# A change to a kernel

A Trainium2 kernel in raw Bass. Each change is traced through the code before it is run; then its result is given, and at the end why.

## The inputs

From the reference program:

~~~python
kernel_name = 'mk_seq_preln_d1_jaxref_r4_7b0c52'
~~~

The reference program's inputs, by name, type and shape:

~~~text
L0_attn_x: float32 [2, 2048, 256]
L0_attn_Wq: float32 [256, 256]
L0_attn_Wk: float32 [256, 256]
L0_attn_Wv: float32 [256, 256]
L0_attn_Wb: float32 [256, 4]
L0_attn_conv_q: float32 [256, 1, 4]
L0_attn_conv_k: float32 [256, 1, 4]
L0_attn_conv_v: float32 [256, 1, 4]
L0_attn_g: float32 [64]
L0_attn_Wo: float32 [256, 256]
L0_ffn_centroids: float32 [8, 256]
L0_ffn_routing_bias: float32 [8]
L0_ffn_Wfc_r: float32 [8, 1024, 256]
L0_ffn_Wproj_r: float32 [8, 256, 1024]
L0_ffn_Wfc_sh: float32 [2, 1024, 256]
L0_ffn_Wproj_sh: float32 [2, 256, 1024]
~~~

## The kernel

This version passes the check below. Parts that the changes do not touch are left out, as marked.

~~~python
from contextlib import ExitStack
import numpy as np
import concourse.bass as bass
from concourse import mybir
ALU = mybir.AluOpType
ACT = mybir.ActivationFunctionType
F32 = mybir.dt.float32
F16 = mybir.dt.float16
I32 = mybir.dt.int32
AX_X = mybir.AxisListType.X
P = 128
BATCH, SEQ, D = 2, 2048, 256
TOK = BATCH * SEQ
NH, HD = 4, 64
# ... lines 15 to 17 left out
DB = D // P
GRP = 512
GT = GRP // P
GROUPS = TOK // GRP
ROUNDS = GROUPS // BATCH
# ... lines 23 to 25 left out
FB = FF // P
N_SH, N_RT, TOPK = 2, 8, 2
SLOTS = N_SH + N_RT
PIECE = 1024
PIECES = 2 * DB * FF // PIECE
SH_PIECES = N_SH * PIECES
# ... lines 32 to 39 left out
XB = XT // P
X_TILES = TOK // XT
TTOK = TOK // P
R_TILES = TOK * TOPK // XT + N_RT - 1
IDX_COLS = R_TILES * XB
X_SCALE = 256.0
W_SCALE = 256.0
# ... lines 47 to 49 left out
FED = 7
FED_ROWS = [row_tile(n, 0) for n in range(FED)]
REST_ROWS = [row_tile(n, 1) for n in range(FED)] + [row_tile(n, h) for n in range(FED, GROUPS) for h in range(GRP // XT)]
EARLY = 5
FINAL = len(REST_ROWS) - EARLY
G_EARLY, G_ROUTED = FED, FED + EARLY
G_FINAL = G_ROUTED + R_TILES
U_EARLY, U_ROUTED = N_SH * FED, N_SH * (FED + EARLY)
U_FINAL = U_ROUTED + R_TILES
PEELED = 8
RANK_STEP = 2
# ... lines 61 to 67 stand in the diff
class Ring:
    def __init__(self, banks, fills, sem_full, sem_empty):
        self.banks, self.fills = banks, fills
        self.at = {name: i for i, (name, _) in enumerate(fills)}
        self.sem_full, self.sem_empty = sem_full, sem_empty
        self.count = {e: sum(o == e for _, o in fills) for e in sem_empty}
        self.rank = [sum(o == e for _, o in fills[:i]) for i, (_, e) in enumerate(fills)]
# ... lines 75 to 78 left out
    def empty(self, n, name):
        i = self.at[name]
        e = self.fills[i][1]
        return self.sem_empty[e], n * self.count[e] + self.rank[i] + 1
# ... lines 83 to 101 left out
TAIL_FILLS = (
# ... lines 103 to 106 left out
    + [(f"x2nT{d}", "act") for d in range(DB)]
    + [("logits", "dve")]
)
AHEAD_FILLS = [(f"xnT{d}", "dve") for d in range(DB)]
SLOTS_A = 16
DOWN_SLOTS = {1: (0, 0), 3: (0, 1), 5: (1, 0), 6: (1, 1)}
UP_SLOT = SLOTS_A - 4 * N_SH
class Tile:
    def __init__(self, g, rows=None, k=None, half=None):
        self.g, self.rows, self.k, self.half = g, rows, k, half
    @property
    def routed(self):
        return self.rows is None
# ... lines 120 to 123 left out
    def par(self):
        return self.k if self.half is not None else self.g % 2
    @property
    def turn(self):
        return self.g - G_EARLY
    @property
    def stores(self):
        return self.half if self.half is not None else self.g // 2
    def unit(self, e=0):
        if self.routed:
            return self.g + (U_ROUTED - G_ROUTED)
        if self.g < G_ROUTED:
            return N_SH * self.g + e
        return N_SH * (self.g - G_FINAL) + U_FINAL + e
    def unit_par(self, e=0):
        return (self.par + U_ROUTED - G_ROUTED) % 2 if self.routed else self.unit(e) % 2
    def shared(self):
        return self.g // 2 + 1 if self.g < G_ROUTED else (self.g - G_FINAL) // 2 + 1 + (
            sum(g % 2 == self.par for g in range(G_ROUTED)))
    def loaded(self):
        return self.shared() - sum(g % 2 == self.par for g in range(FED))
# ... lines 145 to 149 left out
    return Tile(G_ROUTED + i)
def looped_tile(k, j):
    g = G_ROUTED + j
# ... lines 153 to 159 stand in the diff
    base = N_SH * EARLY
    def step(k):
        if k + 1 < len(units):
            up(*units[k + 1])
# ... lines 164 to 173 stand in the diff
    with eng.Fori(PEELED // 2, PEELED // 2 + pairs) as k:
        for j in range(2):
            up(looped_tile(k, j + 1), 0)
            turn(looped_tile(k, j + 2))
            down(looped_tile(k, j), 0)
    for k in range(base + PEELED + 2 * pairs, len(units)):
        step(k)
ACCS, YROWS = 6, 8
PER_FINAL = XB * G_ROUTED // FINAL
ACC_TILES = [XB * r + c for r in FED_ROWS + REST_ROWS[:EARLY] for c in range(XB)]
# ... lines 184 to 187 left out
assert len(COMBOS) == TTOK
def token_tile(combo):
    return ACC_TILES[combo[1]] if combo[0] == "acc" else XB * REST_ROWS[EARLY + combo[1]] + combo[2]
def run_attention(front, back, tail, ahead, down=None, up=None, extra=None):
    for t in range(GROUPS + 4):
        for slot in range(SLOTS_A):
            for stage, n, last in ((back, t - 2, GROUPS), (tail, t - 3, GROUPS), (front, t - 1, GROUPS), (ahead, t, GROUPS),
                                   (down, t - 5, FED), (up, t - 4, FED)):
                if stage and 0 <= n < last:
                    stage(slot, n, n % BATCH)
# ... lines 198 to 209 stand in the diff
    with ctx:
        def sb(name, shape, dt=F32):
            return ctx.enter_context(nc.sbuf_tensor(name, shape, dt))
        def sem(name):
            return ctx.enter_context(nc.semaphore(name))
# ... lines 215 to 219 left out
        arena = W[:, N_SH * PIECES:, :, :].rearrange("p a b c -> p (a b c)").bitcast(F32)
# ... lines 221 to 233 left out
        wstage = sb("wstage", [P, 2, PIECE])
        logits = sb("logits", [P, TTOK, N_RT])
# ... lines 236 to 246 left out
        for tiles, shape, dt in ((xg, (XB, D), F32), (bt, (XB, D), F32), (yo, (XB, D), F32),
                                 (xs, (2, DB, XT), F16), (hs, (2, FB, XT), F16)):
            for _ in range(2):
                tile, late = carve(late_room[:], late, shape, dt)
                tiles.append(tile)
        assert late <= 8192
        at = TABLE_ROOM
        scr = {}
        for name, shape, dt in (("laneh", (TOPK * TTOK, P), F16), ("colh", (2, TOPK * TTOK, IDX_COLS), F16),
                                ("lanec", (P,), F32), ("colc", (IDX_COLS,), F32), ("tilec", (TTOK,), F32),
                                ("partc", (1,), F32), ("lanef", (TOPK, TTOK), F32), ("colf", (TOPK, TTOK), F32),
                                ("partrow", (IDX_COLS,), F32)):
            scr[name], at = carve(arena, at, shape, dt)
# ... lines 260 to 329 left out
        x2nT = oN
# ... lines 331 to 345 left out
        ps = ctx.enter_context(nc.psum_tensor("ps", [P, 8, 512], F32))
# ... lines 347 to 359 left out
        xnT_high = sem("xnT_high")
# ... lines 361 to 412 left out
        rw_in = [sem(f"rw_in{b}") for b in range(2)]
        rw_high = sem("rw_high")
        rw_low = sem("rw_low")
# ... lines 416 to 418 left out
        ranked = sem("ranked")
        picked = sem("picked")
        tops_ready = sem("tops_ready")
# ... lines 422 to 427 stand in the diff
        gath_copied = sem("gath_copied")
        acc_in = [sem(f"acc_in{b}") for b in range(ACCS)]
        y_in = [sem(f"y_in{b}") for b in range(YROWS)]
# ... lines 431 to 438 left out
        tl = Ring([ps[:, b, :] for b in (4, 7)], TAIL_FILLS, sem("tail_full"),
                  {"act": sem("tail_act"), "dve": sem("tail_dve")})
        ah = Ring([ps[:, 7, :]], AHEAD_FILLS, sem("ahead_full"), {"dve": sem("ahead_dve")})
        rank_bank = ps[:, 7, :]
        turn_bank = ps[:, 4, :]
        assert XB == 2 and SLOTS_A - UP_SLOT == 4 * N_SH
        def up_bank(n, c):
            return ps[:, 5 + c % 2, :] if isinstance(n, int) and n < U_EARLY else ps[:, c, :]
# ... lines 447 to 453 left out
        def piece(n, half):
            return W[:, n:n + 1, half, :]
        def weight(slot, k, half, cols):
            if isinstance(slot, int):
                return W[:, slot * PIECES + k, half, cols]
            return W[:, bass.ds(slot + k, 1), half, cols].rearrange("p a n -> p (a n)")
        def x_there(t):
            if t.routed:
                return x_gathered[t.par], 16 * XB * (t.half - G_ROUTED // 2 - (G_ROUTED % 2) * (1 - t.par) + 1 if t.half is not None
# ... lines 463 to 468 left out
        def settled(eng, s, value):
            eng.wait_ge(s, value)
            eng.sem_inc(passed, 1)
        block = ctx.enter_context(nc.Block())
        @block.sync
        def _(sp):
# ... lines 475 to 478 left out
            def load_shared_piece(p):
                if p >= 2:
                    sp.wait_ge(w_split, p - 1)
                sp.dma_start(wstage[:, p % 2, :], w_ffn[p:p + 1].rearrange("a p n -> p (a n)")).then_inc(w_in[p % 2], 16)
# ... lines 483 to 494 left out
            def load_base(t):
                if t.g >= 2:
                    before = t.g - 2 if t.g < G_FINAL + 2 else None
                    if t.g < G_ROUTED:
                        sp.wait_ge(y_out, N_SH * before + 1)
                    elif before is not None:
                        sp.wait_ge(y_out, U_ROUTED)
                    else:
                        sp.wait_ge(y_out, t.unit() - N_SH * 2 + 1)
                sp.dma_start(bt[t.par], rows_of(base_d, t.rows)).then_inc(base_in[t.par], 16)
            def load_tile(t):
                if t.turn >= 2:
                    sp.wait_ge(x_turned, t.turn - 1)
                sp.dma_start(xg[t.par], rows_of(x2n_d, t.rows)).then_inc(x_loaded[t.par], 16)
            def store_acc(t):
                sp.wait_ge(y_out, t.unit(N_SH - 1) + 1)
# ... lines 511 to 528 left out
            sp.wait_ge(xn_ready, GT * GROUPS)
# ... lines 530 to 532 left out
            sp.wait_ge(*tl.empty(GROUPS - 1, "logits"))
# ... lines 534 to 539 left out
            def load_piece(p):
                if p >= 2:
                    sp.wait_ge(rw_low, p - 1)
                else:
                    sp.wait_ge(w_split, SH_PIECES)
                src = w_ffn[SH_PIECES + p:SH_PIECES + p + 1].rearrange("a p n -> p (a n)")
                sp.dma_start(wstage[:, p % 2, :], src).then_inc(rw_in[p % 2], 16)
# ... lines 547 to 560 left out
            def store_routed(t):
                sp.wait_ge(y_out, t.unit() + 1)
# ... lines 563 to 581 left out
            for b in range(2):
                sp.wait_ge(y_stored[b], 16 * sum(g % 2 == b for g in range(G_ROUTED)))
            for a in range(ACCS):
                load_acc(a)
            for v in range(FINAL):
                if v + 2 < FINAL:
                    load_tile(final_tile(v + 2))
                for q in range(PER_FINAL):
                    a = PER_FINAL * v + q
                    sp.wait_ge(combined, TOPK * (COMBOS.index(("acc", a)) + 1))
# ... lines 592 to 599 left out
                sp.wait_ge(combined, TOPK * (COMBOS.index(("own", v, XB - 1)) + 1))
# ... lines 601 to 603 left out
            for b in range(2):
                sp.wait_ge(y_stored[b], 16 * sum(g % 2 == b for g in range(G_FINAL + FINAL)))
        @block.gpsimd
        def _(pool):
# ... lines 608 to 614 left out
            def front(slot, n, b):
# ... lines 616 to 618 left out
                if slot == 9:
                    pool.wait_ge(at_kept, n + 1)
                    if n:
                        pool.wait_ge(*bk.full(n - 1, f"Y{LEVELS - 1}"))
# ... lines 623 to 629 stand in the diff
            def back(slot, n, b):
                pass
            def tail(slot, n, b):
                if slot == 0:
                    pool.wait_ge(*tl.empty(n, f"ZK{DB - 1}"))
# ... lines 635 to 639 left out
                if slot == 5:
                    pool.wait_ge(*tl.empty(n, "oss"))
                    pool.tensor_tensor(oss, oss, minus_half[:, 0:GT * NH], ALU.pow).then_inc(o_rms, 1)
                if slot == 9:
                    pool.wait_ge(stats2, 3 * n + 3)
                    pool.tensor_tensor(rstd2, rstd2, minus_half[:, 0:GT], ALU.pow).then_inc(rstd2_ready, 1)
                if slot == 12:
# ... lines 647 to 653 stand in the diff
            def gather(t, c, rows):
                pool.indirect_dma_start(
                    out=xg[t.par][:, c], out_offset=None, in_=x2n_d,
                    in_offset=bass.IndirectOffsetOnAxis(ap=rows, axis=0)).then_inc(x_gathered[t.par], 16)
            def gather_static(i):
                t = routed_tile(i)
                pool.wait_ge(x_turned, t.turn - 1)
                for c in range(XB):
                    gather(t, c, idx[:, XB * i + c:XB * i + c + 1])
            def gather_looped(k, j):
                t = looped_tile(k, j)
                pool.wait_ge(x_turned, t.turn - 1)
                pool.tensor_copy(gath[:, j, :], idx[:, bass.ds(t.i * XB, XB)]).then_inc(gath_copied, 1)
# ... lines 667 to 672 stand in the diff
            pairs = (R_TILES - 2 - PEELED) // 2
            with pool.Fori(PEELED // 2, PEELED // 2 + pairs) as k:
                for j in range(2):
# ... lines 676 to 678 left out
            for b in range(2):
                pool.wait_ge(y_stored[b], 16 * sum(g % 2 == b for g in range(G_FINAL)))
            for k, combo in enumerate(COMBOS):
                if k >= YROWS:
                    pool.wait_ge(combined, TOPK * (k - YROWS + 1))
                t = token_tile(combo)
                for c in range(TOPK):
# ... lines 686 to 689 left out
        def _(act):
            act.wait_ge(consts_made, CONSTS_MADE)
            act.wait_ge(const_in, CONSTS_IN)
            for a in range(DB):
                act.activation(wp[:, 0, a], wp_stage[:, a], ACT.Copy, scale=W_SCALE).then_inc(wp_high, 1)
# ... lines 695 to 697 left out
            def front(slot, n, b):
# ... lines 699 to 706 left out
                def project(m):
                    act.wait_ge(*fr.full(n, f"proj{m}"))
                    act.activation(pre[:, m, TAPS - 1:], fr.bank(f"proj{m}"), ACT.Copy,
                                   scale=1.0 / (X_SCALE * W_SCALE)).then_inc(pre_ready, 1)
                    act.activation(conv_at(m, b), fr.bank(f"proj{m}"), ACT.Copy,
                                   scale=cw_down[:, m:m + 1]).then_inc(fr.empty(n, f"proj{m}")[0], 1)
                def gate(d):
                    act.wait_ge(*fr.full(n, f"proj{3 * DB + d}"))
                    act.activation(th[b][:, d], fr.bank(f"proj{3 * DB + d}"), ACT.Tanh,
                                   scale=0.5 / (X_SCALE * W_SCALE)).then_inc(fr.empty(n, f"proj{3 * DB + d}")[0], 1)
# ... lines 717 to 722 left out
                if slot == 1:
                    if n >= 2:
                        act.wait_ge(*tl.empty(n - 2, f"ZK{DB - 1}"))
# ... lines 726 to 774 left out
            def tail(slot, n, b):
                if slot == 1:
                    act.wait_ge(q_edges, n + 1)
                    for d in range(DB):
                        act.activation(qsqT[:, d], QT[b][:, d], ACT.Square, scale=EPS ** 0.5).then_inc(q_sq, 1)
                if slot == 3:
                    act.wait_ge(o_ready, n + 1)
                    for d in range(DB):
                        act.activation(osqT[:, d], oT[:, d], ACT.Square, scale=HD ** -0.5).then_inc(o_own_sq, 1)
                if slot == 6:
                    act.wait_ge(o_rms, n + 1)
                    act.copy(rms.rearrange("p k (h e) -> p (k h) e", h=NH),
                             oss.unsqueeze(2).to_broadcast([P, GT * NH, HD])).then_inc(rms_spread, 1)
                if slot == 11:
# ... lines 789 to 792 left out
                    for k in range(GT):
                        act.activation(x2n[:, k], xr[:, k], ACT.Identity, bias=nmr2[:, k:k + 1],
                                       scale=rstd2[:, k:k + 1]).then_inc(x2n_ready, 1)
                if slot == 13:
                    for d in range(DB):
                        put(tl, n, f"x2nT{d}", x2nT[:, d])
                if slot == 14 and n < FED:
                    act.wait_ge(*tl.empty(n, f"x2nT{DB - 1}"))
                    if n >= 2:
# ... lines 802 to 808 stand in the diff
                        act.wait_ge(*ah.full(n - 1, "xnT1"))
# ... lines 810 to 816 stand in the diff
            def gelu(n, c):
                act.wait_ge(up_done, 4 * n + c + 1)
                act.activation(up_bank(n, c), up_bank(n, c), ACT.Gelu,
                               scale=1.0 / (X_SCALE * W_SCALE)).then_inc(gelu_done, 1)
            def high(n, b, c):
                act.wait_ge(gelu_done, 4 * n + c + 1)
                act.activation(hs[b][:, 0, 2 * c:2 * c + 2].rearrange("p f t -> p (f t)"), up_bank(n, c),
                               ACT.Copy, scale=H_SCALE).then_inc(h_high, 1)
            def up_piece(slot, n, b):
                if slot >= UP_SLOT:
                    e, c = divmod(slot - UP_SLOT, 4)
                    u = N_SH * n + e
# ... lines 829 to 832 left out
            def split_piece(slot, t):
                for p in range(SH_PIECES):
                    if (slot, t) == SPLIT_AT[p]:
                        act.wait_ge(w_in[p % 2], 16 * (p // 2 + 1))
                        act.activation(piece(p, 0), wstage[:, p % 2:p % 2 + 1, :], ACT.Copy, scale=W_SCALE).then_inc(w_high, 1)
            run_attention(front, back, tail, ahead, up=up_piece, extra=split_piece)
            act.wait_ge(kept, 1)
            act.wait_ge(route_in, 16 * ROUTE_IN)
            act.activation(scr["sc"], logits[:], ACT.Sigmoid).then_inc(scored, 1)
            act.wait_ge(route, 1)
            act.activation(scr["bl"], scr["z"], ACT.Sigmoid).then_inc(scored, 1)
            def x_high_half(t):
                act.wait_ge(x_turned, t.turn + 1)
                act.wait_ge(up_done, 4 * (t.unit() - (1 if t.routed else N_SH)))
                act.activation(xs[t.par][:, 0].rearrange("p d t -> p (d t)"), turn_bank, ACT.Copy,
                               scale=X_SCALE).then_inc(x_high, 1)
            def unit(n, b):
                gelu(n, 0)
                act.wait_ge(down_done, n - 1)
                for c in range(1, 4):
                    gelu(n, c)
                    high(n, b, c - 1)
# ... lines 855 to 875 stand in the diff
            pe.wait_ge(const_in, CONSTS_IN)
            def fill(ring, n, name):
                if n or ring.at[name] >= len(ring.banks):
# ... lines 879 to 901 left out
            def front(slot, n, b):
# ... lines 903 to 909 left out
                if slot == 0:
                    if not n:
                        pe.wait_ge(wp_low, DB + 1)
                    for d in range(DB):
                        pe.wait_ge(*ah.empty(n, f"xnT{d}"))
# ... lines 915 to 966 left out
                            pe.wait_ge(*bk.empty(n, f"XT{s - 1}"))
                        by_tile(bk, n, f"Z{s}", lambda to, k: pe.matmul(to, XTr[:, k], Y[:, k], start=True, stop=True))
            def tail(slot, n, b):
# ... lines 970 to 977 stand in the diff
                    pe.wait_ge(qk_ready, 3 * (n // BATCH) + (3 if b else 1))
                    w = 1 if b == 0 else BATCH + 1
                    to = fill(tl, n, "corr")
# ... lines 981 to 983 left out
                    last.then_inc(tl.sem_full, 1)
                if slot == 5:
                    pe.wait_ge(o_sq, n + 1)
                    head_sums(fill(tl, n, "oss"), osqT).then_inc(tl.sem_full, 1)
                if slot == 7:
                    pe.wait_ge(rms_spread, n + 1)
                    for d in range(DB):
                        turn_back(tl, n, f"rms{d}", rms, d)
                if slot == 8:
                    pe.wait_ge(*tl.empty(n, f"rms{DB - 1}"))
                    pe.wait_ge(wo_scaled, DB)
                    for h in range(2):
                        to = fill(tl, n, f"attn{h}")
                        for k in range(2):
                            for d in range(DB):
                                last = pe.matmul(to[:, k * D:(k + 1) * D], oN[:, d, (2 * h + k) * P:(2 * h + k + 1) * P],
                                                 wo[:, d], start=(d == 0), stop=(d == DB - 1))
                        last.then_inc(tl.sem_full, 1)
# ... lines 1002 to 1007 stand in the diff
                        pe.wait_ge(*tl.empty(n, f"x2nT{d}"))
                    to = fill(tl, n, "logits")
                    for k in range(GT):
                        for d in range(DB):
                            last = pe.matmul(to[:, k * N_RT:(k + 1) * N_RT], x2nT[:, d, k * P:(k + 1) * P], cen[:, d],
# ... lines 1013 to 1022 stand in the diff
                for f in range(2):
                    cols = slice((2 * c + f) * P, (2 * c + f + 1) * P)
                    parts = [(d, hw, hx) for d in range(DB) for hw, hx in ((0, 0), (0, 1), (1, 0))]
# ... lines 1026 to 1029 left out
            def down_part(b, c, slot):
                parts = [(f, hh, hw) for f in range(FB) for hh, hw in ((0, 0), (0, 1), (1, 0))]
                for q, (f, hh, hw) in enumerate(parts):
                    cols = slice(f % 4 * D, (f % 4 + 1) * D)
# ... lines 1034 to 1036 left out
            def up_piece(slot, n, b):
                if slot >= UP_SLOT:
                    e, c = divmod(slot - UP_SLOT, 4)
                    u = N_SH * n + e
                    if slot == UP_SLOT:
                        if not n:
                            pe.wait_ge(w_split, SH_PIECES)
                        pe.wait_ge(fed_low, n + 1)
                    if e == 0 and c < 2 and n:
                        pe.wait_ge(y_out, N_SH * (n - 1) + c + 1)
# ... lines 1047 to 1049 left out
            def down_piece(slot, n, b):
                if slot in DOWN_SLOTS:
                    e, c = DOWN_SLOTS[slot]
                    if c == 0:
                        pe.wait_ge(h_low, 4 * N_SH * n + 4 + 3 + e)
# ... lines 1055 to 1057 left out
            run_attention(front, back, tail, ahead, down=down_piece, up=up_piece)
            def rank_rows():
                pe.wait_ge(mask_ready, 1)
                maskf = scr["mask"].rearrange("p t e -> p (t e)")
                pe.matmul(rank_bank[:, 0:TTOK * N_RT], scr["rc"][:, 0], maskf, start=True, stop=True)
                pe.matmul(rank_bank[:, TTOK * N_RT:2 * TTOK * N_RT], scr["rc"][:, 1], maskf,
                          start=True, stop=True).then_inc(ranked, 1)
            def table():
                pe.wait_ge(lanes_hot, LANES_HOT)
                pe.wait_ge(cols_hot, TOPK)
                for q in range(TOPK * TTOK):
                    last = pe.matmul(rank_bank[:, 0:2 * IDX_COLS].rearrange("p (a n) -> p a n", a=2), scr["laneh"][:, q], scr["colh"][:, :, q],
                                     start=(q == 0), stop=(q == TOPK * TTOK - 1))
                last.then_inc(table_done, 1)
            def turn(t):
                pe.wait_ge(*x_there(t))
                if not isinstance(t.g, int) or t.turn:
                    pe.wait_ge(x_low, t.turn)
# ... lines 1076 to 1084 left out
            def up(t, e):
                n = t.unit(e)
                if t.routed and isinstance(t.g, int) and t.i < N_RT:
                    if t.i == 0:
                        pe.wait_ge(routed, 1)
                    pe.wait_ge(rw_low, PIECES * (t.i + 1))
                slot = slot_of(t, e)
                pe.wait_ge(x_low, t.turn + 1)
# ... lines 1093 to 1095 left out
            def down(t, e):
# ... lines 1097 to 1103 left out
            def between(k):
# ... lines 1105 to 1111 left out
        def _(dve):
# ... lines 1113 to 1116 left out
            dve.tensor_scalar(cw_down, cw[:, :, TAPS - 1], 1.0 / (X_SCALE * W_SCALE), None, ALU.mult).then_inc(wp_low, 1)
            for a in range(DB):
                dve.wait_ge(wp_high, a + 1)
                dve.scalar_tensor_tensor(wp[:, 1, a], wp_stage[:, a], W_SCALE, wp[:, 0, a],
                                         ALU.mult, ALU.subtract).then_inc(wp_low, 1)
# ... lines 1122 to 1131 left out
            def by_head(a):
                return a.unsqueeze(2).to_broadcast([P, a.shape[-1], HD])
# ... lines 1134 to 1137 left out
            def front(slot, n, b):
# ... lines 1139 to 1174 left out
                if slot == 9:
                    dve.wait_ge(at_kept, n + 1)
                    dve.tensor_tensor(XTr, fr.bank("AT").rearrange("p (k t) -> p k t", k=GT),
# ... lines 1178 to 1184 stand in the diff
            def flat(a):
                return a.rearrange("p k t -> p (k t)")
            def back(slot, n, b):
                if slot < 10 and slot % 2:
# ... lines 1189 to 1191 left out
                    if s == LEVELS - 1:
                        dve.wait_ge(*bk.empty(n, f"Z{s}"))
                        dve.scalar_tensor_tensor(X[b], X[b], 3.0, minus2i.unsqueeze(1).to_broadcast([P, GT, P]),
                                                 ALU.mult, ALU.add).then_inc(tt_ready, 1)
            def tail(slot, n, b):
# ... lines 1197 to 1199 left out
                if slot == 0:
                    if n:
                        dve.wait_ge(*tl.full(n - 1, "corr"))
# ... lines 1203 to 1209 left out
                    for d in range(DB):
                        name = f"ZK{d}"
                        dve.wait_ge(*tl.full(n, name))
                        if n and d == 0:
                            dve.wait_ge(v_products, n)
                        dve.scalar_tensor_tensor(ZB[:, d], th[b][:, d], 1.0, tl.bank(name),
                                                 ALU.add, ALU.mult).then_inc(tl.empty(n, name)[0], 1)
                    dve.wait_ge(*tl.empty(n, f"ZK{DB - 1}"))
# ... lines 1218 to 1220 left out
                if slot == 2:
# ... lines 1222 to 1237 left out
                    dve.tensor_tensor(chunks(oT), chunks(QT[b]), before.to_broadcast([P, DB, GCH, CH]), ALU.mult).then_inc(edge_u, 1)
                    own = wu[:, :, :, 0:e]
                    four = lambda a: a[:, :, 0:e].rearrange("p (d c) t -> p d c t", d=DB)
                    dve.tensor_tensor(own, four(kE[b]), before.to_broadcast([P, DB, GCH, e]), ALU.mult).then_inc(edge_u, 1)
                    dve.wait_ge(edge_u, at + 2)
                    dve.tensor_tensor(own, four(vE[b]), own, ALU.subtract).then_inc(edge_u, 1)
                    dve.wait_ge(edge_u, at + 3)
                    dve.wait_ge(*tl.full(n, "corr"))
                    w = 1 if b == 0 else BATCH + 1
                    sums = tl.bank("corr")[:, 0:GCH * w].rearrange("p (c t) -> p c t", t=w).unsqueeze(1)
                    if b:
                        dve.tensor_tensor(cross.unsqueeze(3), own[:, :, :, 0:1], sums[:, :, :, 2:3].to_broadcast([P, DB, GCH, 1]),
# ... lines 1250 to 1252 left out
                        dve.scalar_tensor_tensor(flat_own, cross.rearrange("p d c -> p (d c)").unsqueeze(2), -1.5, flat_own,
                                                 ALU.mult, ALU.add).then_inc(edge_u, 1)
                        dve.wait_ge(edge_u, at + 5)
                    dve.tensor_tensor(own, own, sums[:, :, :, 0:e].to_broadcast([P, DB, GCH, e]),
                                      ALU.mult).then_inc(tl.empty(n, "corr")[0], 1)
                    dve.wait_ge(*tl.empty(n, "corr"))
# ... lines 1259 to 1261 left out
                if slot == 5:
                    dve.wait_ge(*tl.full(n, "oss"))
                    dve.tensor_copy(oss, tl.bank("oss")[:, 0:GT * NH]).then_inc(tl.empty(n, "oss")[0], 1)
                if slot == 7:
                    for d in range(DB):
                        dve.wait_ge(*tl.full(n, f"rms{d}"))
                        dve.tensor_tensor(oN[:, d], oT[:, d], tl.bank(f"rms{d}"), ALU.mult).then_inc(tl.empty(n, f"rms{d}")[0], 1)
                if slot == 8:
                    dve.wait_ge(xr_in[b], 16 * (it + 1))
                    for h in range(2):
                        name = f"attn{h}"
                        dve.wait_ge(*tl.full(n, name))
                        part = xr[:, 2 * h:2 * h + 2].rearrange("p k d -> p (k d)")
                        dve.tensor_tensor(part, part, tl.bank(name), ALU.add).then_inc(tl.empty(n, name)[0], 1)
                if slot == 9:
                    dve.wait_ge(*tl.empty(n, "attn1"))
# ... lines 1278 to 1281 left out
                if slot == 14:
                    dve.wait_ge(*tl.full(n, "logits"))
                    at = b * (TTOK // BATCH) + GT * it
                    dve.tensor_copy(logits[:, at:at + GT, :],
                                    tl.bank("logits")[:, 0:GT * N_RT].rearrange("p (k e) -> p k e", e=N_RT)).then_inc(tl.empty(n, "logits")[0], 1)
                    if n < FED:
                        dve.wait_ge(fed_high, n + 1)
# ... lines 1289 to 1301 stand in the diff
                                                 ALU.mult, ALU.subtract).then_inc(ah.empty(n, f"xnT{d}")[0], 1)
            def low(n, b, c):
                dve.wait_ge(h_high, 4 * n + c + 1)
                hi, lo = (hs[b][:, q, 2 * c:2 * c + 2].rearrange("p f t -> p (f t)") for q in range(2))
                dve.scalar_tensor_tensor(lo, up_bank(n, c), H_SCALE, hi, ALU.mult, ALU.subtract).then_inc(h_low, 1)
            def y_shared(t, e):
                n, b = t.unit(e), t.unit_par(e)
# ... lines 1309 to 1316 left out
                dve.scalar_tensor_tensor(flat(yo[t.par]), down_bank(b), 1.0 / (H_SCALE * W_SCALE),
                                         flat(bt[t.par] if e == 0 else yo[t.par]), ALU.mult, ALU.add).then_inc(y_out, 1)
            def up_piece(slot, n, b):
                if slot >= UP_SLOT:
                    e, c = divmod(slot - UP_SLOT, 4)
                    low(N_SH * n + e, e, c)
# ... lines 1323 to 1325 left out
            def split_piece(slot, t):
                for p in range(SH_PIECES):
                    if (slot, t) == SPLIT_AT[p]:
                        dve.wait_ge(w_high, p + 1)
                        dve.scalar_tensor_tensor(piece(p, 1), wstage[:, p % 2:p % 2 + 1, :], W_SCALE, piece(p, 0),
                                                 ALU.mult, ALU.subtract).then_inc(w_split, 1)
            run_attention(front, back, tail, ahead, down=down_piece, up=up_piece, extra=split_piece)
            dve.wait_ge(*tl.empty(GROUPS - 1, "logits"))
            dve.sem_inc(kept, 1)
            dve.wait_ge(route_in, 16 * ROUTE_IN)
            r = scr
            step = [0]
            def then(ins, s=route):
                step[0] += 1
                ins.then_inc(route, 1)
                dve.wait_ge(route, step[0])
            def over_tiles(a):
                return a.unsqueeze(1).to_broadcast([P, TTOK, a.shape[-1]])
            def over_experts(a):
                return a.unsqueeze(2).to_broadcast([P, a.shape[-1], N_RT])
            then(dve.tensor_tensor(r["z"], logits[:], over_tiles(r["biasc"]), ALU.add))
            then(dve.memset(r["onec"], 1.0))
            def pick(hot):
                then(dve.tensor_reduce(r["m"], r["bl"], AX_X, ALU.max))
                then(dve.tensor_tensor(r["tmp"], r["bl"], over_experts(r["m"]), ALU.is_equal))
                then(dve.tensor_tensor(r["tmp"], r["tmp"], over_tiles(r["prefc"]), ALU.mult))
                then(dve.tensor_reduce(r["mx"], r["tmp"], AX_X, ALU.max))
                then(dve.tensor_tensor(hot, r["tmp"], over_experts(r["mx"]), ALU.is_equal))
            rank = rank_bank[:, 0:TTOK * N_RT].rearrange("p (t e) -> p t e", e=N_RT)
            count = rank_bank[:, TTOK * N_RT:2 * TTOK * N_RT].rearrange("p (t e) -> p t e", e=N_RT)
            def router(part):
                if part == 0:
                    dve.wait_ge(scored, 2)
                    pick(r["oh1"])
                    then(dve.scalar_tensor_tensor(r["bl"], r["oh1"], -2.0, r["bl"], ALU.mult, ALU.add))
                if part == 1:
                    pick(r["oh2"])
                    dve.tensor_tensor(r["mask"], r["oh1"], r["oh2"], ALU.add).then_inc(mask_ready, 1)
                if part == 2:
                    dve.wait_ge(ranked, 1)
                    for e in range(N_RT):
                        then(dve.tensor_tensor_scan(r["inc"][:, :, e], r["onec"], count[:, :, e], 0.0, ALU.mult, ALU.add))
                    whole = r["inc"][:, TTOK - 1, :].unsqueeze(2).to_broadcast([P, N_RT, X_TILES])
                    steps = r["kc"].unsqueeze(1).to_broadcast([P, N_RT, X_TILES])
                    then(dve.tensor_tensor(r["cmp"], whole, steps, ALU.is_gt))
                    then(dve.tensor_reduce(r["nb"], r["cmp"], AX_X, ALU.add))
                    then(dve.tensor_scalar(r["nb"], r["nb"], 1.0, None, ALU.max))
                    then(dve.tensor_tensor_scan(r["tb"], r["onec"][:, 0:N_RT], r["nb"], 0.0, ALU.mult, ALU.add))
                    then(dve.tensor_tensor(r["start"], r["tb"], r["nb"], ALU.subtract))
                    then(dve.tensor_scalar(r["start"], r["start"], float(XT), None, ALU.mult))
                    then(dve.tensor_tensor(r["pos"], r["inc"], count, ALU.subtract))
                    then(dve.tensor_tensor(r["pos"], r["pos"], rank, ALU.add))
                    then(dve.tensor_tensor(r["pos"], r["pos"], over_tiles(r["start"]), ALU.add))
                if part == 3:
                    for c, hot in enumerate(("oh1", "oh2")):
                        then(dve.tensor_tensor(r["tmp"], r[hot], r["pos"], ALU.mult))
                        then(dve.tensor_reduce(r["p12"][:, c], r["tmp"], AX_X, ALU.add))
                    then(dve.tensor_copy(pos_i[:], r["p12"]))
                    then(dve.tensor_scalar(lane[:], pos_i[:], P - 1, None, ALU.bitwise_and))
# ... lines 1385 to 1409 stand in the diff
                    then(dve.tensor_reduce(r["es"], r["cmpt"], AX_X, ALU.add))
                    then(dve.tensor_scalar(r["es"], r["es"], float(N_RT - 1), None, ALU.min))
                    dve.tensor_scalar(eid[:], r["es"], float(PIECES), float(SH_PIECES), ALU.mult, ALU.add).then_inc(routed, 1)
                if part == TABLE_STEP:
                    dve.wait_ge(table_done, 1)
                    then(dve.tensor_copy(r["partrow"], rank_bank[:, IDX_COLS:2 * IDX_COLS]))
                    dve.tensor_tensor(idx[:], rank_bank[:, 0:IDX_COLS], r["partrow"], ALU.add).then_inc(idx_ready, 1)
                    for c, hot in enumerate(("oh1", "oh2")):
                        then(dve.tensor_tensor(r["tmp"], r[hot], r["sc"], ALU.mult))
                        then(dve.tensor_reduce(r["s12"][:, c], r["tmp"], AX_X, ALU.add))
                    dve.tensor_tensor(score_diff[:], r["s12"][:, 0], r["s12"][:, 1], ALU.subtract).then_inc(picked, 1)
            def x_low_half(t):
                dve.wait_ge(x_high, t.turn + 1)
                hi, lo = (xs[t.par][:, q].rearrange("p d t -> p (d t)") for q in range(2))
                dve.scalar_tensor_tensor(lo, turn_bank, X_SCALE, hi, ALU.mult, ALU.subtract).then_inc(x_low, 1)
            def unit_of(t, e):
# ... lines 1426 to 1437 stand in the diff
                if combo[0] == "acc":
                    dve.wait_ge(acc_in[combo[1] % ACCS], 16 * (combo[1] // ACCS + 1))
                    sums = acc[combo[1] % ACCS]
# ... lines 1441 to 1443 left out
                for c in range(TOPK):
                    if c:
                        dve.wait_ge(combined, TOPK * k + c)
                    dve.scalar_tensor_tensor(sums, yrow[slot][:, c], wtop[:, c, t:t + 1], sums,
                                             ALU.mult, ALU.add).then_inc(combined, 1)
            def y_of(t, e):
                n, b = t.unit(e), t.unit_par(e)
                if not t.routed:
                    y_shared(t, e)
                    if isinstance(t.g, int) and t.g >= G_FINAL:
                        v = t.g - G_FINAL
                        if e == 0:
                            if v == 0:
                                dve.wait_ge(tops_ready, TOPK)
# ... lines 1458 to 1462 left out
                                combine(COMBOS.index(("own", v, c)))
                    return
                dve.wait_ge(down_done, n + 1)
# ... lines 1466 to 1472 stand in the diff
    masks = np.zeros((P, LEVELS, P), np.float32)
    heads = (i[:, None] // HD == i[None, :] // HD).astype(np.float32)
    for s in range(LEVELS):
# ... lines 1476 to 1480 left out
    before = np.stack([(i[:, None] < i[None, :]), np.ones((P, P))], axis=1).astype(np.float32)
    def row(a):
        return np.ascontiguousarray(np.broadcast_to(np.asarray(a, np.float32), (P, len(a))))
    return {
# ... lines 1485 to 1487 left out
        "lane_iota": row(np.arange(P)), "col_iota": row(np.arange(IDX_COLS)), "tok_base": row(P * np.arange(TTOK)),
        "part_iota": i[:, None].astype(np.float32),
    }
def laid_out(i):
    def split(w):
        return np.ascontiguousarray(np.asarray(w).reshape(-1, P, w.shape[-1]).transpose(1, 0, 2))
    conv = np.concatenate([i[f"L0_attn_conv_{c}"].reshape(D, TAPS) for c in "qkv"])
    up = np.concatenate([i["L0_ffn_Wfc_sh"], i["L0_ffn_Wfc_r"]]).transpose(0, 2, 1)
    down = np.concatenate([i["L0_ffn_Wproj_sh"], i["L0_ffn_Wproj_r"]]).transpose(0, 2, 1)
    up = up.reshape(SLOTS, DB, P, PIECE)
    down = down.reshape(SLOTS, FB, P, D).transpose(0, 2, 1, 3).reshape(SLOTS, P, PIECES // 2, PIECE).transpose(0, 2, 1, 3)
    return {
        "x": i["L0_attn_x"].reshape(TOK, D),
        "w_proj": split(np.concatenate([i[f"L0_attn_W{c}"] for c in "qkv"] + [np.repeat(i["L0_attn_Wb"], HD, axis=1)], axis=1)),
        "conv_w": split(conv),
        "g_col": split(np.tile(i["L0_attn_g"], NH)[:, None])[:, :, 0],
        "w_o": split(i["L0_attn_Wo"]),
        "cent": split(i["L0_ffn_centroids"].T),
        "bias": np.ascontiguousarray(np.broadcast_to(i["L0_ffn_routing_bias"], (P, N_RT))),
        "w_ffn": np.concatenate([up, down], axis=1).reshape(SLOTS * PIECES, P, PIECE),
# ... lines 1508 to 1522 left out
~~~

## The check

Each version is built for the chip and then run in the instruction-level simulator with its race detector on. The run must end, and the outputs must be finite and agree with the reference within bounds. A version can fail by a data race, a semaphore race, a deadlock, NaN or inf, wrong values, a read of memory that it has not written, or a refusal by the build. The simulator fills memory that was never written with NaN and refuses most reads of bytes that still belong to an earlier tile. The race detector takes semaphore waits and drains, with what follows from them, as order. Queue order serves between TensorE's matmuls and transposes, except in the row-tile case below; on another engine it does not order a compute instruction's write after an earlier compute instruction's read, whatever the distance. It also counts as data races, when nothing orders them, two engines on one PSUM bank and 32-partition quadrant, reads included; two matmuls from different row tiles of one tiling mode into one bank and quadrant; and two Pool instructions in which different Q7 cores both read or both write the same 16 partitions, the cores being counted from each operand's start partition. A wait on an engine's compute instruction covers its earlier compute instructions. Most reads of SBUF or PSUM bytes last written under another tensor's name are refused, padding included.

## Change 1, to the kernel above

~~~diff
--- before.py
+++ after.py
@@ -61,7 +61,7 @@
 TABLE_STEP = 7
 LANE_TILES = 8
 LANES_HOT = TOPK * TTOK // LANE_TILES
-LOADS = [2] * 9 + [0] * (N_SH * EARLY - 9) + [3, 3, 3, 3, 2]
+LOADS = [2] * 9 + [1] + [2] * 6 + [1]
 TABLE_ROOM = (RT_PIECES - 13) * PIECE
 TABLE_PIECE = RT_PIECES - 13
 assert sum(LOADS) == RT_PIECES
@@ -153,7 +153,7 @@
     return Tile(2 * k + g, None, g % 2, k + g // 2)
 def final_tile(v):
     return Tile(G_FINAL + v, REST_ROWS[EARLY + v])
-def late_units(eng, turn, up, down, between=None):
+def late_units(eng, turn, up, down, between=None, spare=None):
     units = [(early_tile(v), e) for v in range(EARLY) for e in range(N_SH)]
     units += [(routed_tile(i), 0) for i in range(R_TILES)]
     units += [(final_tile(v), e) for v in range(FINAL) for e in range(N_SH)]
@@ -164,10 +164,14 @@
         if k + 2 < len(units) and units[k + 2][1] == 0:
             turn(units[k + 2][0])
         down(*units[k])
+        if spare and k + 1 < len(LOADS):
+            spare(k + 1)
         if between:
             between(k)
     turn(units[0][0])
     up(*units[0])
+    if spare:
+        spare(0)
     for k in range(base + PEELED):
         step(k)
     pairs = (R_TILES - 2 - PEELED) // 2
@@ -198,12 +202,6 @@
             if extra:
                 extra(slot, t)
 SPLIT_AT = [(8, 1), (9, 1), (13, 1), (14, 1), (8, 2), (9, 2), (13, 2), (14, 2)]
-TOPS_STEP = len(LOADS)
-def step_of(t, e):
-    if not isinstance(t.g, int) or t.g >= G_FINAL:
-        return None
-    k = t.unit(e) - U_EARLY
-    return k if k <= TOPS_STEP else None
 def build(nc, x, w_proj, conv_w, g_col, w_o, cent, bias, w_ffn,
           ident, lvl_masks, eye2, head_sel, head_ones, block_tri, row_iota, tile_iota, pref, lane_iota, col_iota, tok_base, part_iota, out):
     ctx = ExitStack()
@@ -422,6 +420,7 @@
         routed = sem("routed")
         lanes_hot = sem("lanes_hot")
         cols_hot = sem("cols_hot")
+        cols_tagged = sem("cols_tagged")
         table_done = sem("table_done")
         idx_ready = sem("idx_ready")
         x_gathered = [sem(f"x_gathered{b}") for b in range(2)]
@@ -623,7 +622,7 @@
                     for s in range(1, LEVELS):
                         pool.tensor_tensor(CT[:, s - 1], AT, masks[:, s].unsqueeze(1).to_broadcast([P, GT, P]),
                                            ALU.mult).then_inc(masked, 1)
-                if slot == 11:
+                if slot == 13:
                     pool.wait_ge(*fr.empty(n, "edges"))
                     kept_edges = esq[:, 0:DB * GCH * (b + 1)]
                     pool.tensor_tensor(kept_edges, kept_edges, minus_half[:, 0:DB * GCH * (b + 1)], ALU.pow).then_inc(enorm, 1)
@@ -647,7 +646,7 @@
                     pool.wait_ge(x2n_ready, GT * n + GT)
                     pool.tensor_tensor(xr, xr, x2n, ALU.add).then_inc(base_ready, 1)
             def ahead(slot, n, b):
-                if slot == 11:
+                if slot == 4:
                     pool.wait_ge(stats, 3 * n + 3)
                     pool.tensor_tensor(rstd, rstd, minus_half[:, 0:GT], ALU.pow).then_inc(rstd_ready, 1)
             run_attention(front, back, tail, ahead)
@@ -667,6 +666,12 @@
                 settled(pool, gath_copied, t.i - (PEELED - 1))
                 for c in range(XB):
                     gather(t, c, gath[:, j, c:c + 1])
+            for c in range(TOPK):
+                half = scr["colh"][:, 0, TTOK * c:TTOK * (c + 1)]
+                if not c:
+                    pool.wait_ge(cols_tagged, 1)
+                pool.tensor_tensor(half, half, scr["tilec"].unsqueeze(2).to_broadcast([P, TTOK, IDX_COLS]),
+                                   ALU.mult).then_inc(cols_hot, 1)
             pool.wait_ge(idx_ready, 1)
             for i in range(PEELED):
                 gather_static(i)
@@ -802,7 +807,7 @@
                         act.wait_ge(up_done, 4 * N_SH * (n - 1))
                     act.activation(xs[n % 2][:, 0], x2nT[:, :, 0:XT], ACT.Copy, scale=X_SCALE).then_inc(fed_high, 1)
             def ahead(slot, n, b):
-                if slot == 12:
+                if slot == 9:
                     act.wait_ge(nmr_ready, n + 1)
                     if n:
                         act.wait_ge(*fr.full(n - 1, "tokK1"))
@@ -810,7 +815,7 @@
                     for k in range(GT):
                         act.activation(xn[:, k], xl[:, k], ACT.Identity, bias=nmr[:, k:k + 1],
                                        scale=rstd[:, k:k + 1]).then_inc(xn_ready, 1)
-                if slot == 13:
+                if slot == 10:
                     for d in range(DB):
                         act.wait_ge(*ah.full(n, f"xnT{d}"))
                         act.activation(xnT[:, 0, d], ah.bank(f"xnT{d}"), ACT.Copy, scale=X_SCALE).then_inc(xnT_high, 1)
@@ -855,21 +860,20 @@
                 high(n, b, 3)
             def unit_of(t, e):
                 unit(t.unit(e), t.unit_par(e))
-                k = step_of(t, e)
-                if k is not None:
-                    for p in range(sum(LOADS[:k]), sum(LOADS[:k + 1])):
-                        act.wait_ge(rw_in[p % 2], 16 * (p // 2 + 1))
-                        if p == TABLE_PIECE:
-                            act.wait_ge(table_done, 1)
-                        act.activation(piece(SH_PIECES + p, 0), wstage[:, p % 2:p % 2 + 1, :], ACT.Copy,
-                                       scale=W_SCALE).then_inc(rw_high, 1)
-                if k == TOPS_STEP:
+            def split(k):
+                for p in range(sum(LOADS[:k]), sum(LOADS[:k + 1])):
+                    act.wait_ge(rw_in[p % 2], 16 * (p // 2 + 1))
+                    if p == TABLE_PIECE:
+                        act.wait_ge(table_done, 1)
+                    act.activation(piece(SH_PIECES + p, 0), wstage[:, p % 2:p % 2 + 1, :], ACT.Copy,
+                                   scale=W_SCALE).then_inc(rw_high, 1)
+                if k == len(LOADS) - 1:
                     act.wait_ge(picked, 1)
                     for c in range(TOPK):
                         act.activation(wtop[:, c], score_diff[:], ACT.Sigmoid, scale=1.0 - 2.0 * c).then_inc(tops_ready, 1)
             def nothing(*_):
                 pass
-            late_units(act, x_high_half, unit_of, nothing)
+            late_units(act, x_high_half, unit_of, nothing, spare=split)
         @block.tensor
         def _(pe):
             pe.wait_ge(consts_made, CONSTS_MADE)
@@ -970,8 +974,6 @@
                 if slot == 0:
                     pe.wait_ge(tt_ready, n + 1)
                     for d in range(DB):
-                        if d == 1:
-                            pe.wait_ge(*ah.empty(min(n + 2, GROUPS - 1), "xnT1"))
                         by_tile(tl, n, f"ZK{d}", lambda to, k: pe.matmul(
                             to, Kt[b][:, k, d * P:(d + 1) * P], X[b][:, k], start=True, stop=True))
                 if slot == 1:
@@ -1002,6 +1004,8 @@
                 if slot == 12:
                     pe.wait_ge(x2n_ready, GT * (n + 1))
                     for d in range(DB):
+                        if d == 1:
+                            pe.wait_ge(*ah.empty(min(n + 3, GROUPS - 1), "xnT1"))
                         turn_back(tl, n, f"x2nT{d}", x2n, d)
                 if slot == 14:
                     for d in range(DB):
@@ -1013,10 +1017,10 @@
                                              start=(d == 0), stop=(d == DB - 1))
                     last.then_inc(tl.sem_full, 1)
             def ahead(slot, n, b):
-                if slot == 13:
+                if slot == 10:
                     pe.wait_ge(xn_ready, GT * (n + 1))
                     if n >= 3:
-                        pe.wait_ge(*tl.empty(n - 3, f"x2nT{DB - 1}"))
+                        pe.wait_ge(*tl.empty(n - 3, "attn1"))
                     for d in range(DB):
                         turn_back(ah, n, f"xnT{d}", xn, d)
             def up_part(n, c, slot, x_halves):
@@ -1178,7 +1182,7 @@
                                       masks[:, 0].unsqueeze(1).to_broadcast([P, GT, P]), ALU.mult).then_inc(fr.empty(n, "AT")[0], 1)
                     dve.wait_ge(*fr.empty(n, "AT"))
                     dve.tensor_tensor(XTr, XTr, idt[:].unsqueeze(1).to_broadcast([P, GT, P]), ALU.add).then_inc(x0t_ready, 1)
-                if slot == 12:
+                if slot == 14:
                     dve.wait_ge(enorm, n + 1)
                     rn = esq[:, 0:DB * GCH * (b + 1)].rearrange("p (c t) -> p c t", t=b + 1)
                     dve.tensor_tensor(edge(QT[b], b), edge(QT[b], b), rn, ALU.mult).then_inc(q_edges, 1)
@@ -1289,13 +1293,13 @@
                         dve.scalar_tensor_tensor(xs[n % 2][:, 1], x2nT[:, :, 0:XT], X_SCALE, xs[n % 2][:, 0],
                                                  ALU.mult, ALU.subtract).then_inc(fed_low, 1)
             def ahead(slot, n, b):
-                if slot == 10:
+                if slot == 3:
                     dve.wait_ge(xl_in[b], 16 * (n // BATCH + 1))
                     layer_stats(n, xl, bn, mv, rstd, stats)
-                if slot == 11:
+                if slot == 6:
                     dve.wait_ge(rstd_ready, n + 1)
                     dve.scalar_tensor_tensor(nmr, mv[:, :, 0], -1.0, rstd, ALU.mult, ALU.mult).then_inc(nmr_ready, 1)
-                if slot == 13:
+                if slot == 10:
                     for d in range(DB):
                         dve.wait_ge(xnT_high, DB * n + d + 1)
                         dve.scalar_tensor_tensor(xnT[:, 1, d], ah.bank(f"xnT{d}"), X_SCALE, xnT[:, 0, d],
@@ -1385,25 +1389,21 @@
                     then(dve.tensor_copy(r["lanef"], lane[:]))
                     then(dve.tensor_scalar(col[:], pos_i[:], 7, None, ALU.logical_shift_right))
                     then(dve.tensor_copy(r["colf"], col[:]))
+                hot, tagged = r["colh"][:, 0], r["colh"][:, 1]
                 if part == 4:
-                    for c in range(TOPK):
-                        for q in range(TTOK // LANE_TILES):
-                            tiles = slice(LANE_TILES * q, LANE_TILES * (q + 1))
-                            dve.tensor_tensor(r["laneh"][:, TTOK * c + LANE_TILES * q:TTOK * c + LANE_TILES * (q + 1)],
-                                              r["lanec"].unsqueeze(1).to_broadcast([P, LANE_TILES, P]),
-                                              r["lanef"][:, c, tiles].unsqueeze(2).to_broadcast([P, LANE_TILES, P]),
-                                              ALU.is_equal).then_inc(lanes_hot, 1)
-                hot, tagged = r["colh"][:, 0], r["colh"][:, 1]
-                if part == 5:
                     own = r["colf"].rearrange("p c t -> p (c t)").unsqueeze(2).to_broadcast([P, TOPK * TTOK, IDX_COLS])
                     then(dve.tensor_tensor(hot, r["colc"].unsqueeze(1).to_broadcast([P, TOPK * TTOK, IDX_COLS]), own,
                                            ALU.is_equal))
-                    then(dve.tensor_scalar(tagged, hot, r["partc"], None, ALU.mult))
+                    dve.tensor_scalar(tagged, hot, r["partc"], None, ALU.mult).then_inc(cols_tagged, 1)
+                if part in (5, 6):
+                    c = part - 5
+                    for q in range(TTOK // LANE_TILES):
+                        tiles = slice(LANE_TILES * q, LANE_TILES * (q + 1))
+                        dve.tensor_tensor(r["laneh"][:, TTOK * c + LANE_TILES * q:TTOK * c + LANE_TILES * (q + 1)],
+                                          r["lanec"].unsqueeze(1).to_broadcast([P, LANE_TILES, P]),
+                                          r["lanef"][:, c, tiles].unsqueeze(2).to_broadcast([P, LANE_TILES, P]),
+                                          ALU.is_equal).then_inc(lanes_hot, 1)
                 if part == 6:
-                    for c in range(TOPK):
-                        half = hot[:, TTOK * c:TTOK * (c + 1)]
-                        dve.tensor_tensor(half, half, r["tilec"].unsqueeze(2).to_broadcast([P, TTOK, IDX_COLS]),
-                                          ALU.mult).then_inc(cols_hot, 1)
                     tiles = r["tc"].unsqueeze(2).to_broadcast([P, R_TILES, N_RT])
                     ends = r["tb"].unsqueeze(1).to_broadcast([P, R_TILES, N_RT])
                     then(dve.tensor_tensor(r["cmpt"], ends, tiles, ALU.is_le))
@@ -1426,12 +1426,11 @@
                 n, b = t.unit(e), t.unit_par(e)
                 for c in range(4):
                     low(n, b, c)
-                k = step_of(t, e)
-                if k is not None:
-                    for p in range(sum(LOADS[:k]), sum(LOADS[:k + 1])):
-                        dve.wait_ge(rw_high, p + 1)
-                        dve.scalar_tensor_tensor(piece(SH_PIECES + p, 1), wstage[:, p % 2:p % 2 + 1, :], W_SCALE,
-                                                 piece(SH_PIECES + p, 0), ALU.mult, ALU.subtract).then_inc(rw_low, 1)
+            def split(k):
+                for p in range(sum(LOADS[:k]), sum(LOADS[:k + 1])):
+                    dve.wait_ge(rw_high, p + 1)
+                    dve.scalar_tensor_tensor(piece(SH_PIECES + p, 1), wstage[:, p % 2:p % 2 + 1, :], W_SCALE,
+                                             piece(SH_PIECES + p, 0), ALU.mult, ALU.subtract).then_inc(rw_low, 1)
             def combine(k):
                 combo, slot = COMBOS[k], k % YROWS
                 dve.wait_ge(y_in[slot], 16 * TOPK * (k // YROWS + 1))
@@ -1466,7 +1465,7 @@
                 dve.wait_ge(y_stored[t.par], 16 * t.stores)
                 dve.tensor_scalar(yo[t.par].rearrange("p k d -> p (k d)"), down_bank(b),
                                   1.0 / (H_SCALE * W_SCALE), None, ALU.mult).then_inc(y_out, 1)
-            late_units(dve, x_low_half, unit_of, y_of, between=router)
+            late_units(dve, x_low_half, unit_of, y_of, between=router, spare=split)
 def constants():
     i = np.arange(P)
     same = (i[:, None] // CH) == (i[None, :] // CH)
~~~

### Trace

1. The diff in order, without judgement.
 - `LOADS` changes to 17 entries.
 - `late_units` gains `spare`, called with 0 and then with `k + 1` after `down`.
 - `step_of` and `TOPS_STEP` go.
 - Semaphore `cols_tagged` is new.
 - Pool `front` edges move from slot 11 to 13, and Pool `ahead` from 11 to 4.
 - Pool takes over the `colh` times `tilec` product.
 - ACT `ahead` moves from 12 and 13 to 9 and 10.
 - ACT piece splitting and `tops_ready` move into `split`.
 - PE `tail` slot 0 loses the wait on `ah.empty(min(n + 2, ...), "xnT1")`.
 - PE `tail` slot 12 gains a wait on `ah.empty(min(n + 3, ...), "xnT1")`.
 - PE `ahead` moves from 13 to 10 and waits for `attn1` in place of `x2nT1`.
 - DVE edges move from 12 to 14, and DVE `ahead` from 10, 11, 13 to 3, 6, 10.
 - Router parts 4 to 6 are rearranged, and DVE gets `split`.

2. Does `LOADS` still sum to `RT_PIECES`? `w_ffn` up is reshaped to `(SLOTS, DB, P, PIECE)`, so FF is 1024, PIECES is 4 and the routed pieces number 32. The new sum is 18 + 1 + 12 + 1 = 32. The assertion holds.

3. Can PE wait for a routed weight that is split too late? `up` of routed tile i is unit 10 + i, called in step 9 + i, with `pe.wait_ge(rw_low, PIECES * (t.i + 1))`. Splits 0 to k are queued before step k. Step 9 needs 4 and has 19. Step 12 needs 16 and has 25. Step 15 needs 28 and has 31. Step 16 needs 32 and has 32. `spare` ends with split(16) in step 15, and the static steps run to 17, so every split is called. SP's order of `load_piece` is left out.

4. Are the tables overwritten early? `TABLE_PIECE` is 32 - 13 = 19. Splits 0 to 9 cover pieces 0 to 18, and split(10), called in step 9, begins with 19. ACT has `if p == TABLE_PIECE: act.wait_ge(table_done, 1)`. DVE's part 7 comes after step 7, ahead of its own split(10). `partrow` lies about 9455 words past the room's start, in piece 28, which is loaded only after `rw_low` reaches 27, and DVE gives that after part 7. Closed.

5. Is Pool's product ordered and legal? DVE writes `hot`, waits through `then`, reads it for `tagged` and increments `cols_tagged`. Pool waits for 1, then multiplies halves 0:32 and 32:64 in place, all SBUF. `tilec` arrives by DMA under `route_in`, which DVE waited for before `cols_tagged`. The two Pool instructions start at partition 0 on disjoint columns. Values reach 128 * 31 = 3968, exact in fp16. `cols_hot` reaches 2, as PE's `table` expects.

6. Does `lanes_hot` still reach its total? Parts 5 and 6 give 4 each, hence 8, and `LANES_HOT` is 64 // 8 = 8. Previously the last table input also came in part 6, so PE's point of waiting sees no later producer. `routed` comes in part 6, before PE's wait in step 9.

7. Is `tops_ready` produced? ACT `split(16)` waits for `picked` from DVE part 7 and increments it twice. DVE wants `TOPK` only in the final tiles. Closed.

8. Does the moved statistics chain still close within one trip? The order is DVE 3, Pool 4, DVE 6, ACT 9, PE 10, then ACT and DVE 10. Each producer's slot precedes or equals its consumer's. ACT slot 9 waits for `fr.full(n - 1, "tokK1")`. PE's slot for `tokK1` is left out, so this cannot be settled from the text. The edges chain runs Pool 13, DVE 14, and `q_edges` is wanted by ACT in `tail` slot 1, later.

9. PSUM bank 7 is shared: `tl = Ring([ps[:, b, :] for b in (4, 7)], ...)` and `ah = Ring([ps[:, 7, :]], ...)`. `bank(name)` takes no trip number, so fills alternate by their place in the list: `ZK0` on 4, `ZK1` on 7, with later bank 7 fills such as `attn1` and `x2nT1`. In trip t, `tail` handles t - 3 and `ahead` handles t. At slot 10 `ahead(n)` waits for `attn1` of n - 3, drained from slot 8 of the same trip. At slot 12 `x2nT1` of m waits for `xnT1` of m + 3, filled at slot 10 of the same trip. Both directions close for t from 3 on, without a cycle.

10. What guards `ZK1` against the previous trip's `xnT1`? For n = 1 at t = 4, the last `ah` fill is xnT1(3) at t = 3. PE waited for its drain before x2nT1(0) at t = 3, slot 12. A middle trip, n = 4 at t = 7, is likewise covered by x2nT1(3) waiting for xnT1(6). In the last tail, n = 7, the index is capped at 7 and was waited for already.

11. Now n = 0 at t = 3. The last `ah` fill is xnT1(2), at t = 2, slot 10. No tail ran at t = 2, so no `x2nT1` wait stands between. The old slot 0 wait with `min(0 + 2, 7)` named exactly this drain, and it is removed. `fill(tl, 0, "ZK1")` waits only `if n or ring.at[name] >= len(ring.banks)`; n is 0 and the place is 1 of 2 banks, so it does not wait.

12. Does another PE wait cover it? The front's `pe.wait_ge(*ah.empty(n, f"xnT{d}"))` for n = 2 is also in slot 0 of t = 3, but `run_attention` takes `tail` before `front`. The front at t = 2 covered only xnT1(1). `tt_ready` for n = 0 comes from DVE `back`, `slot < 10 and slot % 2`, at t = 2, slot 9 or sooner, hence before DVE's slot 10 read of xnT1(2). Work that DVE queues after slot 10 at t = 2 is the slot 14 edges and piece splits. Their printed consumers on PE, `qk_ready` in tail slot 1 and `w_split` in `up_piece` at t = 4, come after `ZK1(0)`. PE lines 915 to 966 are left out; of what they wait for, only something behind DVE's slot 10 would close this.

13. The access left unordered is DVE's `scalar_tensor_tensor` reading bank 7 for group 2, against PE's matmuls writing bank 7 for ZK1 of group 0. The Trainium skill's PSUM page says that TensorE writing while VectorE or ScalarE reads the same bank and quadrant is a collision, and that the hardware does not arbitrate. Two engines here need a semaphore, and the printed one is gone.

14. Weighing: the router, weight and table changes close by count. The `tokK1` slot and SP's order are unseen. The first-trip gap on bank 7 follows from printed lines and is met at t = 3. The forecast is a data race reported between the group 2 `xnT1` read and the group 0 `ZK1` write.

Verdict before the run: it fails with a data race (chance of passing: 24 in 100).

### Result

The version failed with a data race.

~~~text
PsumBankConflict: PSUM bank conflict (core 0): PE WRITE(ps) and the earlier DVE READ(ps) both use PSUM bank 7, partitions 0-31, and nothing orders them: the earlier instruction is DVE instruction #104 and engine PE is only synchronized with DVE instructions through #103.
Prior Instruction I-14179 : DVE TensorScalarPtr wait:S[xnT_high]>=6 out=[dt.float16@W_set+33808:[[81920, 128], [1, 512]]] in=[dt.float32@ps_set+3584:[[4096, 128], [1, 512]], 256, dt.float16@W_set+32784:[[81920, 128], [1, 512]]] op0=AluOpType.mult reverse0=False op1=AluOpType.subtract reverse1=False apply_transpose=False is_tensor_scalar_addr=False is_scalar_tensor_tensor=True is_tensor_tensor_scan=False negate_second_output=False  update:S[ahead_dve]++1
Current Instruction I-3178 :  PE Matmult out=[dt.float32@ps_set+3584:[[4096, 128], [1, 128]]] in=[dt.float32@W_set+32520:[[40960, 128], [1, 128]], dt.float32@W_set+24456:[[40960, 128], [1, 128]]] start_tensor_calc=True stop_tensor_calc=True tile_size=(128, 128) tile_position=(0, 0) 
~~~

## Trying a fix

Steps 11 and 12 found it: `xnT_high` >= 6 marks DVE #104 as the xnT1 read of group 2 (2 * 2 + 1 + 1), bank 7. PE, ordered only through DVE #103, writes ZK1 of group 0 there. That first ZK1 needs the removed wait.

~~~diff
--- before.py
+++ after.py
@@ -975,4 +975,6 @@
                     pe.wait_ge(tt_ready, n + 1)
                     for d in range(DB):
+                        if d == 1 and not n:
+                            pe.wait_ge(*ah.empty(2, "xnT1"))
                         by_tile(tl, n, f"ZK{d}", lambda to, k: pe.matmul(
                             to, Kt[b][:, k, d * P:(d + 1) * P], X[b][:, k], start=True, stop=True))
~~~

The wait names DVE's drain of xnT1(2), which itself follows ACT's read through `xnT_high`. That drain is queued in trip 2, and PE's front awaits it in trip 3 slot 0 anyway, so no cycle arises. Later groups keep the change's wait before x2nT1. The remaining risk is what the first stop hid: later trips, the left-out loads of SP and the late units. The printed counts there close, so passing is likely. Chance of passing: 85 in 100.

The patched version passed the check.

The run confirms that the added wait removes the reported conflict and that nothing behind it fails the check; the patched version was not run on a chip. It cures the fault: PE now has DVE's drain before the write. PE's front awaits the same drain later in that slot, and the moved wait stays for later groups. The printed code shows no second place to mend.

## Why change 1 failed

The deciding rule is the checker's and the Trainium skill's PSUM page's: accesses of different engines to one bank and quadrant must be ordered, as by a semaphore, reads included. Before the change, the wait with `min(n + 2, GROUPS - 1)` gave that order in every group. A run on a chip would be harmed if the two overlapped: the page reports `PSUM_COLLISION` and wrong reads, and the matmul could also overwrite `xnT1` before it is read (not run).

The trace in hindsight. The forecast was right. Step 11 decided it, and step 10 showed why only group 0 is exposed; both hold. The conclusion of step 12 holds too, but nothing printed makes `qk_ready` an output of the slot 14 edges: the printed line increments `q_edges`, whose printed waiter is ACT. Step 12 rested partly on the left-out PE lines; the message settles that nothing brings PE past the DVE instruction before the read. Step 13 names DVE's read, as does the message. Recounted, the sums of steps 2 and 3 and the place in piece 28 of step 4 agree. Step 8's doubt over `tokK1`, and SP's unseen order, are settled for the check by the patched version, which keeps both.

To carry over. When a wait that guards a shared buffer or PSUM bank moves from the start of one pipeline trip to the end of the one before, check the first trip of that stage, which has no predecessor to carry it.
